# A change to a kernel

A Trainium2 kernel in Tile for eight cores. Each change is traced through the code before it is run; then its result is given, and at the end why.

## The inputs

From the reference program:

~~~python
kernel_name = 'mk_seq_preln_d1_jaxref_r8_c0f5d7'
_drawn_inputs = setup_float32
def setup_float32(seed: int=0):
    np.random.seed(seed)
    _w = jnp.asarray
    def _L0_attn_setup():
        import jax, jax.numpy as jnp
        import numpy as np
        EPS = 1e-08
        def log_g(x):
            return jnp.where(x >= 0, jnp.log(jax.nn.relu(x) + 0.5 + EPS), -jax.nn.softplus(-x) + EPS)
        key = jax.random.key(0)
        k_x, k_w = jax.random.split(key)
        B, S, D, H = (8, 512, 128, 128)
        x_t = jax.random.normal(k_x, (B, S, D), dtype=jnp.float32)
        std = np.sqrt(2.0 / (5.0 * (3 * H)))
        W = jax.random.normal(k_w, (3 * H, D), dtype=jnp.float32) * std
        return {'x_t': x_t, 'W': W}
    _L0_attn_in = _L0_attn_setup()
    def _L0_ffn_setup():
        import jax, jax.numpy as jnp
        import numpy as np
        B, S, D, E, F = (2, 256, 128, 8, 512)
        key = jax.random.key(0)
        k1, k2, k3, k4 = jax.random.split(key, 4)
        x = jax.random.normal(k1, (B, S, D), dtype=jnp.float32)
        gate_w = jax.random.normal(k2, (E, D), dtype=jnp.float32) * 0.02
        w1 = jax.random.normal(k3, (E, D, F), dtype=jnp.float32) * 0.02
        w2 = jax.random.normal(k4, (E, F, D), dtype=jnp.float32) * 0.02
        return {'x': x, 'gate_w': gate_w, 'w1': w1, 'w2': w2}
    _L0_ffn_in = _L0_ffn_setup()
    _d = {'L0_attn_x_t': _L0_attn_in['x_t'], 'L0_attn_W': _L0_attn_in['W'], 'L0_ffn_gate_w': _L0_ffn_in['gate_w'], 'L0_ffn_w1': _L0_ffn_in['w1'], 'L0_ffn_w2': _L0_ffn_in['w2']}
    _x0 = _d['L0_attn_x_t']
    _d['L0_attn_x_t'] = jax.random.normal(jax.random.fold_in(jax.random.key(0), 1), (16, 256, 128), dtype=_x0.dtype)
    del _x0
    return _d
def setup_float32(seed=0):
    import zlib
    import numpy as np
    out = dict(_drawn_inputs(seed))
    spreads = {}
    factors = {}
    for name, (base, spread) in spreads.items():
        noise = np.random.default_rng([zlib.crc32(name.encode()), seed]).standard_normal(out[name].shape)
        drawn = base * np.exp(spread * noise) if base else spread * noise
        out[name] = jnp.asarray(drawn.astype(out[name].dtype))
    for name, factor in factors.items():
        out[name] = (out[name] * factor).astype(out[name].dtype)
    return out
def setup_inputs():
    return {k: jnp.asarray(v).astype(jnp.bfloat16) for k, v in setup_float32(0).items()}
~~~

## The kernel

This version passes the check below.

~~~python
import concourse.bass as bass
from concourse import mybir
from concourse.libnrt import PhysicalAddress
from concourse.replica_groups import get_dma_mask_from_physical, logical_to_physical_core_id
AF = mybir.ActivationFunctionType
OP = mybir.AluOpType
AX = mybir.AxisListType
BF = mybir.dt.bfloat16
F16 = mybir.dt.float16
F32 = mybir.dt.float32
U32 = mybir.dt.uint32
I32 = mybir.dt.int32
ET = mybir.EngineType
B, S, D, E, F = 16, 256, 128, 8, 512
T = 4
C = 64
NS = E * C
NX = D + E + 1
LN_EPS = 1e-05
EPS = 1e-08
def mask_to_root(arm, r):
    base = arm.logical - arm.logical % 8
    node = arm.node_id_4
    return get_dma_mask_from_physical(logical_to_physical_core_id(base + r, node), logical_to_physical_core_id(base, node))
def input_shard_spec():
    return {"L0_attn_x_t": (("core_a", "core_b", "hbm"), None, None)}
def kernel(tc, ins, outs):
    nc = tc.nc
    out = outs[0]
    x_in = ins["L0_attn_x_t"]
    w_in = ins["L0_attn_W"]
    gw_in = ins["L0_ffn_gate_w"]
    w1_in = ins["L0_ffn_w1"]
    w2_in = ins["L0_ffn_w2"]
    with (
        tc.sbuf_pool(name="const", bufs=1) as cp,
        tc.sbuf_pool(name="work", bufs=4) as wp,
        tc.tile_pool(name="psa", bufs=3, space=bass.MemoryType.PSUM) as psa,
        tc.tile_pool(name="psb", bufs=2, space=bass.MemoryType.PSUM) as psb,
        tc.tile_pool(name="psr", bufs=1, space=bass.MemoryType.PSUM) as psr,
        tc.tile_pool(name="psx", bufs=2, space=bass.MemoryType.PSUM) as psx,
    ):
        x = cp.tile([128, 2, 2, D], BF, name="x")
        w = cp.tile([128, 3, D], BF, name="w")
        gw = cp.tile([E, D], BF, name="gw")
        xv = x_in[:, :, :].rearrange("b (p j) d -> b p j d", j=2)
        nc.sync.dma_start(out=x[:, 0], in_=xv[0])
        nc.scalar.dma_start(out=x[:, 1], in_=xv[1])
        nc.sync.dma_start(out=w[:], in_=w_in[:, :].rearrange("(c p) d -> p c d", p=128))
        nc.scalar.dma_start(out=gw[:], in_=gw_in[:, :])
        w1 = cp.tile([128, E, F], BF, name="w1")
        w2 = cp.tile([128, E, 4, D], BF, name="w2")
        for e in range(0, E, 4):
            nc.sync.dma_start(out=w1[:, e : e + 4], in_=w1_in[e : e + 4, :, :].rearrange("e d f -> d e f"))
            nc.sync.dma_start(out=w2[:, e : e + 4], in_=w2_in[e : e + 4, :, :].rearrange("e (p c) d -> p e c d", c=4))
        eps = cp.tile([128, 1], F32, name="eps")
        mhalf = cp.tile([128, 1], F32, name="mhalf")
        onesb = cp.tile([128, 128], BF, name="onesb")
        ident = cp.tile([128, 128], BF, name="ident")
        identh = cp.tile([128, 128], F16, name="identh")
        aug = cp.tile([128, 2, NX], F32, name="aug")
        tri = cp.tile([128, 128], BF, name="tri")
        iota8 = cp.tile([128, 2, E], F32, name="iota8")
        base = cp.tile([1, 2, E], BF, name="base")
        iotas = cp.tile([128, NS], F16, name="iotas")
        iotap = cp.tile([128, 4], F32, name="iotap")
        every = [cp.tile([128, 8, 2, D], BF, name=f"every{b}") for b in range(2)]
        nc.vector.memset(onesb[:], 1.0)
        nc.vector.memset(eps[:], LN_EPS)
        nc.vector.memset(mhalf[:], -0.5)
        for i in range(2):
            nc.vector.memset(aug[:, i, D + E : NX], (-1.0 if i == 0 else 1.0) / D)
        nc.gpsimd.affine_select(out=ident[:], in_=onesb[:], compare_op=OP.is_equal, fill=0.0, base=0,
                                pattern=[[-1, 128]], channel_multiplier=1)
        nc.gpsimd.affine_select(out=tri[:], in_=onesb[:], compare_op=OP.is_gt, fill=0.0, base=0,
                                pattern=[[1, 128]], channel_multiplier=-1)
        nc.gpsimd.iota(iota8[:], pattern=[[0, 2], [1, E]], base=0, channel_multiplier=0, allow_small_or_imprecise_dtypes=True)
        nc.gpsimd.iota(base[:], pattern=[[0, 2], [C, E]], base=0, channel_multiplier=0, allow_small_or_imprecise_dtypes=True)
        nc.gpsimd.iota(iotas[:], pattern=[[1, NS]], base=0, channel_multiplier=0, allow_small_or_imprecise_dtypes=True)
        nc.gpsimd.iota(iotap[:], pattern=[[2 * C, 4]], base=0, channel_multiplier=1, allow_small_or_imprecise_dtypes=True)
        for b in range(2):
            nc.gpsimd.memset(every[b][:].bitcast(F32), 0.0)
        nc.gpsimd.tensor_copy(aug[:, 0, 0:D], ident[:])
        nc.gpsimd.tensor_copy(identh[:], ident[:])
        wT = cp.tile([128, 3, 128], BF, name="wT")
        st = cp.tile([128, 4, 6], F32, name="st")
        mv = cp.tile([128, 4, 2], F32, name="mv")
        sd = cp.tile([128, 4], F32, name="sd")
        rs = cp.tile([128, 4], F32, name="rs")
        xn = cp.tile([128, 4, D], BF, name="xn")
        xnT = [cp.tile([128, S], BF, name=f"xnT{b}") for b in range(2)]
        sp = [cp.tile([128, 2, S], F32, name=f"sp{b}") for b in range(2)]
        dd = [cp.tile([128, S], F32, name=f"d{b}") for b in range(2)]
        gsum = cp.tile([E, 1], F32, name="gsum")
        gm = cp.tile([E, 1], F32, name="gm")
        gwc = cp.tile([E, D], F32, name="gwc")
        xr = cp.tile([128, 4, 128], F32, name="xr")
        fg = [cp.tile([128, S], F32, name=f"fg{b}") for b in range(2)]
        sh = [cp.tile([128, S], F32, name=f"sh{b}") for b in range(2)]
        gg = [cp.tile([128, S], F32, name=f"gg{b}") for b in range(2)]
        v = [cp.tile([128, S], F32, name=f"v{b}") for b in range(2)]
        hT = [cp.tile([128, S], F32, name=f"hT{b}") for b in range(2)]
        res = [cp.tile([128, 2, D], BF, name=f"res{b}") for b in range(2)]
        m8 = [cp.tile([128, 2, 8], F32, name=f"m8{b}") for b in range(2)]
        i8 = [cp.tile([128, 2, 8], U32, name=f"i8{b}") for b in range(2)]
        mask = [cp.tile([128, 2, E], BF, name=f"mask{b}") for b in range(2)]
        prod = [cp.tile([128, 2, E], F32, name=f"prod{b}") for b in range(2)]
        slot = [cp.tile([128, 2], F32, name=f"slot{b}") for b in range(2)]
        slot16 = [cp.tile([128, 2], F16, name=f"slot16{b}") for b in range(2)]
        nm = [cp.tile([128, 2], F32, name=f"nm{b}") for b in range(2)]
        st2 = [[cp.tile([128, 6], F32, name=f"st2{b}{j}") for j in range(2)] for b in range(2)]
        va = [[cp.tile([128, 2], F32, name=f"va{b}{j}") for j in range(2)] for b in range(2)]
        vs = [[cp.tile([128, 1], F32, name=f"vs{b}{j}") for j in range(2)] for b in range(2)]
        rs2 = [[cp.tile([128, 1], F32, name=f"rs2{b}{j}") for j in range(2)] for b in range(2)]
        xc = [cp.tile([128, 2, D], BF, name=f"xc{b}") for b in range(2)]
        P = [cp.tile([128, 2, NS], BF, name=f"P{b}") for b in range(2)]
        xs = [[cp.tile([128, NS // n], BF, name=f"xs{b}{i}") for i in range(n)] for b, n in ((0, 2), (1, 1))]
        srow = [cp.tile([128, S], F16, name=f"srow{b}") for b in range(2)]
        PT = [[cp.tile([128, S], BF, name=f"PT{b}{q}") for q in range(4)] for b in range(2)]
        warm = cp.tile([128, 1], F32, name="warm")
        def stats(b):
            for j in range(2):
                nc.vector.bn_stats(st[:, 2 * b + j], x[:, b, j])
        def spread(b):
            for j in range(2):
                nc.vector.bn_aggr(mv[:, 2 * b + j], st[:, 2 * b + j])
            bs = slice(2 * b, 2 * b + 2)
            nc.scalar.activation(sd[:, bs], mv[:, bs, 1], AF.Sqrt, bias=eps[:])
        def inverse(b):
            bs = slice(2 * b, 2 * b + 2)
            nc.vector.reciprocal(rs[:, bs], sd[:, bs])
        def normed(b, j, eng, pn):
            t = 2 * b + j
            eng.tensor_scalar(xn[:, t], x[:, b, j], mv[:, t, 0:1], rs[:, t : t + 1], op0=OP.subtract, op1=OP.mult)
            nc.tensor.transpose(pn[:, j], xn[:, t], ident[:])
        def gates(b, pn):
            nc.vector.tensor_copy(xnT[b][:].rearrange("d (p j) -> d j p", j=2), pn[:])
            g = psa.tile([128, 2, S], F32, tag="pa", name="gfi")
            for c in range(2):
                nc.tensor.matmul(g[:, c], lhsT=wT[:, c], rhs=xnT[b][:], start=True, stop=True)
            nc.scalar.activation(sp[b][:], g[:], AF.Softplus, scale=-1.0)
        def drive(b, gh):
            nc.vector.scalar_tensor_tensor(gg[b][:], gh[b][:], 0.5 + EPS, sh[b][:], op0=OP.add, op1=OP.max)
        def weigh(b, eng):
            eng.scalar_tensor_tensor(v[b][:], fg[b][:], 1.0, gg[b][:], op0=OP.subtract, op1=OP.mult)
        def scan(b):
            nc.vector.tensor_tensor_scan(hT[b][:], fg[b][:], v[b][:], 0.0, op0=OP.mult, op1=OP.add)
        def add_state(b):
            for j in range(2):
                hj = hT[b][:].rearrange("d (p j) -> d j p", j=2)[:, j]
                nc.tensor.matmul(x1[b][:, j], lhsT=hj, rhs=aug[:, 1], start=False, stop=j == 1)
        def peak(b):
            for j in range(2):
                nc.vector.max(m8[b][:, j], x1[b][:, j, D : D + E])
        def moments(b, j):
            nc.vector.bn_stats(st2[b][j][:], x1[b][:, j, 0:D])
        def choose(b):
            for j in range(2):
                nc.vector.max_index(i8[b][:, j], m8[b][:, j], x1[b][:, j, D : D + E])
        def variance(b, j):
            nc.vector.bn_aggr(va[b][j][:], st2[b][j][:])
        def rstd(b, j):
            nc.vector.tensor_scalar(vs[b][j][:], va[b][j][:, 1:2], LN_EPS, None, op0=OP.add)
            nc.gpsimd.tensor_tensor(rs2[b][j][:], vs[b][j][:], mhalf[:], op=OP.pow)
        def onehot(b):
            nc.vector.tensor_tensor(mask[b][:], iota8[:], i8[b][:, :, 0:1].to_broadcast([128, 2, E]), op=OP.is_equal)
        t = {}
        def rank(b):
            rk = t["rk", b] = psr.tile([128, 2, E], F32, tag="pr", name="rk")
            nc.tensor.matmul(rk[:], lhsT=onesb[0:1, :], rhs=base[:], start=True, stop=False)
            nc.tensor.matmul(rk[:, 0], lhsT=tri[:], rhs=mask[b][:, 0], start=False, stop=False)
            nc.tensor.matmul(rk[:, 1], lhsT=onesb[:], rhs=mask[b][:, 0], start=False, stop=False)
            nc.tensor.matmul(rk[:, 1], lhsT=tri[:], rhs=mask[b][:, 1], start=False, stop=True)
        def centre(b):
            nc.scalar.copy(nm[b][:], x1[b][:, :, D + E])
            for j in range(2):
                nc.scalar.activation(xc[b][:, j], x1[b][:, j, 0:D], AF.Identity, bias=nm[b][:, j : j + 1])
        def pick(b):
            nc.vector.tensor_tensor(prod[b][:], mask[b][:], t["rk", b][:], op=OP.mult)
        def place(b):
            nc.vector.tensor_reduce(slot[b][:], prod[b][:], axis=AX.X, op=OP.add)
        def place16(b):
            nc.vector.tensor_copy(slot16[b][:], slot[b][:])
        def spread_slots(b):
            psl = t["psl", b] = psr.tile([128, 2, 128], F32, tag="pr", name="psl")
            for j in range(2):
                nc.tensor.matmul(psl[:, j], lhsT=slot16[b][:, j : j + 1].to_broadcast([128, 128]), rhs=identh[:], start=True, stop=True)
        def slotrow(b):
            nc.scalar.copy(srow[b][:], t["psl", b][:].rearrange("p t q -> p (t q)"))
        def sortmat(b, j):
            nc.vector.tensor_scalar(P[b][:, j], iotas[:], slot[b][:, j : j + 1], rs2[b][j][:], op0=OP.is_equal, op1=OP.mult)
        def gather(b, j):
            k = len(xs[b])
            n = NS // k
            for i in range(k):
                if j == 0:
                    t["xs", b, i] = psa.tile([128, n], F32, tag="pa", name="pxs")
            for i in range(k):
                nc.tensor.matmul(t["xs", b, i][:], lhsT=xc[b][:, j], rhs=P[b][:, j, i * n : (i + 1) * n], start=j == 0, stop=j == 1)
        def sorted_rows(b, i, eng):
            if eng is nc.scalar:
                eng.copy(xs[b][i][:], t["xs", b, i][:])
            else:
                eng.tensor_copy(xs[b][i][:], t["xs", b, i][:])
        def unsortmat(b, q):
            nc.vector.tensor_scalar(PT[b][q][:], srow[b][:], iotap[:, q : q + 1], None, op0=OP.is_equal)
        def up(b, q):
            h = t["h", b, q] = psa.tile([128, 2, 4, C], F32, tag="pa", name="h")
            for k in range(2):
                e = 2 * q + k
                n = E // len(xs[b])
                for c in range(4):
                    nc.tensor.matmul(h[:, k, c], lhsT=w1[:, e, c::4], rhs=xs[b][e // n][:, (e % n) * C : (e % n + 1) * C],
                                     start=True, stop=True)
        def act(b, q):
            g = t["g", b, q] = wp.tile([128, 2, 4, C], BF, name="g")
            nc.scalar.activation(g[:], t["h", b, q][:], AF.Gelu)
        def down(b, q):
            o = t["o", b, q] = psb.tile([128, D], F32, tag="pb", name="o")
            for c in range(4):
                for k in range(2):
                    nc.tensor.matmul(o[k * C : (k + 1) * C], lhsT=t["g", b, q][:, k, c], rhs=w2[:, 2 * q + k, c], start=c == 0, stop=c == 3)
        def outb(b, q):
            ob = t["ob", b, q] = wp.tile([128, D], BF, name="ob")
            nc.vector.tensor_copy(ob[:], t["o", b, q][:])
        def back(b, q):
            for j in range(2):
                nc.tensor.matmul(x1[b][:, j, 0:D], lhsT=PT[b][q][:, j * 128 : (j + 1) * 128], rhs=t["ob", b, q][:],
                                 start=False, stop=q == 3 and j == 1, skip_group_check=True)
        def result(b, eng):
            if eng is nc.scalar:
                eng.copy(res[b][:], x1[b][:, :, 0:D])
            else:
                eng.tensor_copy(res[b][:], x1[b][:, :, 0:D])
        def busy(n, pool=psb, tag="pb"):
            pb = pool.tile([128, 512], F32, tag=tag, name="busy")
            for _ in range(n):
                nc.tensor.matmul(pb[:], lhsT=ident[:], rhs=x[:].rearrange("p b j d -> p (b j d)"), start=True, stop=True)
        with tc.manual_schedule(engines={ET.PE, ET.Activation, ET.DVE}):
            pxr = psx.tile([128, 4, 128], BF, tag="px", name="pxr")
            for b in range(2):
                for j in range(2):
                    nc.tensor.transpose(pxr[:, 2 * b + j], x[:, b, j], ident[:])
            pw = psr.tile([128, 3, 128], BF, tag="pr", name="pw")
            for c in range(3):
                nc.tensor.transpose(pw[:, c], w[:, c], ident[:])
            pn = [psb.tile([128, 2, 128], BF, tag="pb", name="pn") for b in range(2)]
            stats(0)
            spread(0)
            stats(1)
            nc.scalar.copy(xr[:], pxr[:])
            inverse(0)
            spread(1)
            nc.scalar.copy(wT[:], pw[:])
            normed(0, 0, nc.vector, pn[0])
            normed(0, 1, nc.vector, pn[0])
            inverse(1)
            normed(1, 0, nc.vector, pn[1])
            normed(1, 1, nc.vector, pn[1])
            gates(0, pn[0])
            gates(1, pn[1])
            nc.vector.tensor_reduce(gsum[:], gw[:], axis=AX.X, op=OP.add)
            nc.vector.tensor_scalar(gm[:], gsum[:], 1.0 / D, None, op0=OP.mult)
            nc.vector.tensor_scalar(gwc[:], gw[:], gm[:], None, op0=OP.subtract)
            gh = [psb.tile([128, S], F32, tag="pb", name="gh") for b in range(2)]
            for b in range(2):
                nc.tensor.matmul(gh[b][:], lhsT=wT[:, 2], rhs=xnT[b][:], start=True, stop=True)
            pg = psr.tile([128, E], F32, tag="pr", name="pg")
            nc.tensor.transpose(pg[:], gwc[:], aug[0:E, 0, 0:E])
            busy(1, psa, "pa")
            nc.vector.tensor_copy(aug[:, 0, D : D + E], pg[:])
            nc.vector.tensor_scalar(aug[:, 1, 0 : D + E], aug[:, 0, 0 : D + E], -1.0, None, op0=OP.mult)
            for b in range(2):
                nc.vector.tensor_tensor(dd[b][:], sp[b][:, 0], sp[b][:, 1], op=OP.subtract)
            x1 = []
            for b in range(2):
                xl = psx.tile([128, 2, NX], F32, tag="px", name="x1")
                for j in range(2):
                    nc.tensor.matmul(xl[:, j], lhsT=xr[:, 2 * b + j], rhs=aug[:, 0], start=j == 0, stop=False)
                x1.append(xl)
            for b in range(2):
                nc.scalar.activation(sh[b][:], gh[b][:], AF.Sigmoid)
            for b in range(2):
                nc.scalar.activation(fg[b][:], dd[b][:], AF.Sigmoid, scale=-1.0)
            nc.scalar.activation(warm[:], eps[:], AF.Gelu)
            drive(0, gh)
            drive(1, gh)
            weigh(0, nc.vector)
            weigh(1, nc.vector)
            scan(0)
            scan(1)
            busy(2, psa, "pa")
            add_state(0)
            add_state(1)
            plan = [
                (19.90, peak, 0), (20.06, moments, 0, 0), (20.26, choose, 0), (20.41, variance, 0, 0), (20.49, moments, 0, 1),
                (20.68, onehot, 0), (20.77, rstd, 0, 0), (20.84, variance, 0, 1), (20.91, peak, 1), (21.06, rstd, 0, 1),
                (21.13, moments, 1, 0), (21.33, choose, 1), (21.48, pick, 0), (21.56, onehot, 1), (21.70, place, 0),
                (21.78, moments, 1, 1), (21.98, sortmat, 0, 0), (22.30, sortmat, 0, 1), (22.63, place16, 0),
                (22.70, variance, 1, 0), (22.78, variance, 1, 1), (22.85, pick, 1), (22.94, rstd, 1, 0), (23.00, rstd, 1, 1),
                (23.08, place, 1), (23.28, place16, 1), (23.70, sortmat, 1, 0), (24.02, unsortmat, 0, 0), (24.20, sortmat, 1, 1),
                (24.53, unsortmat, 0, 1), (24.73, unsortmat, 0, 2), (24.92, unsortmat, 0, 3), (25.16, sorted_rows, 1, 0, nc.vector),
                (25.83, outb, 0, 0), (26.10, outb, 0, 1), (26.30, unsortmat, 1, 0), (26.50, unsortmat, 1, 1), (26.70, unsortmat, 1, 2),
                (26.90, unsortmat, 1, 3), (27.40, outb, 0, 2), (27.70, outb, 0, 3), (28.60, result, 0, nc.vector),
                (28.95, outb, 1, 0), (29.20, outb, 1, 1), (29.60, outb, 1, 2), (29.80, outb, 1, 3), (30.50, result, 1, nc.scalar),
                (20.80, centre, 0), (22.10, centre, 1), (23.10, sorted_rows, 0, 0, nc.scalar), (23.37, sorted_rows, 0, 1, nc.scalar),
                (23.64, slotrow, 0), (24.00, act, 0, 0), (24.48, act, 0, 1), (24.96, act, 0, 2), (25.45, act, 0, 3),
                (25.93, slotrow, 1), (26.47, act, 1, 0), (26.95, act, 1, 1), (28.07, act, 1, 2), (28.55, act, 1, 3),
                (19.95, busy, 1), (20.97, rank, 0), (21.30, busy, 2), (21.85, rank, 1), (22.40, gather, 0, 0), (22.78, gather, 0, 1),
                (23.04, spread_slots, 0), (23.17, busy, 1), (23.50, up, 0, 0), (23.77, up, 0, 1), (24.03, up, 0, 2), (24.30, spread_slots, 1),
                (24.43, gather, 1, 0), (24.70, gather, 1, 1), (25.00, up, 0, 3), (25.37, down, 0, 0), (25.63, down, 0, 1),
                (26.00, up, 1, 0), (26.30, back, 0, 0), (26.43, up, 1, 1), (26.70, back, 0, 1), (26.94, down, 0, 2), (27.20, down, 0, 3),
                (27.60, up, 1, 2), (27.87, up, 1, 3), (28.10, back, 0, 2), (28.25, back, 0, 3), (28.50, down, 1, 0), (28.75, down, 1, 1),
                (29.03, down, 1, 2), (29.30, down, 1, 3), (29.70, back, 1, 0), (29.80, back, 1, 1), (29.90, back, 1, 2), (30.10, back, 1, 3),
            ]
            for _, stage, *args in sorted(plan, key=lambda p: p[0]):
                stage(*args)
        with tc.collective(replica_groups=[list(range(8))], shared_outs=[every[0][:], every[1][:]], sems=2) as cc:
            sems = cc.sems
            for arm in tc.SwitchCoreId([ET.Pool], n=256):
                me = arm.logical % 8
                if me == 0:
                    total = 0
                    for r in range(1, 8):
                        total += bin(mask_to_root(arm, r)).count("1")
                    cc.wait_entry_barrier(synchronizes=[every[0][:], every[1][:]])
                    for b in range(2):
                        cc.wait_inc(sems[b], total, acquire=[every[b][:]])
                else:
                    root = PhysicalAddress.from_phys(logical_to_physical_core_id(arm.logical - me, arm.node_id_4), node_id=arm.node_id_4)
                    for b in range(2):
                        cc.remote_dma(every[b][:, me], res[b][:], remote_sem=sems[b], pid=root.pnc, routing_id=root.rid,
                                      dma_engine_mask=mask_to_root(arm, me))
        ov = out[:, :, :].rearrange("(r b) (p j) d -> b p r j d", r=8, j=2)
        for b in range(2):
            eng = nc.sync if b == 0 else nc.scalar
            eng.dma_start(out=ov[b][:, 0], in_=res[b][:])
            eng.dma_start(out=ov[b][:, 1:4], in_=every[b][:, 1:4])
            eng.dma_start(out=ov[b][:, 4:8], in_=every[b][:, 4:8])
~~~

## The check

Each version is built for the chip and then run in the instruction-level simulator with its race detector on. The run must end, and the outputs must be finite and agree with the reference within bounds. A version can fail by a data race, a semaphore race, a deadlock, NaN or inf, wrong values, a read of memory that it has not written, or a refusal by the build. The simulator fills memory that was never written with NaN and refuses most reads of bytes that still belong to an earlier tile. Tile gives a tile its slot at its first write; tiles of one tag take their slots in the order in which the code first writes them, while other ready work may be reordered; a deadlock over slots is found when the kernel is built.

## Change 1, to the kernel above

~~~diff
--- before.py
+++ after.py
@@ -117,6 +117,7 @@
         xs = [[cp.tile([128, NS // n], BF, name=f"xs{b}{i}") for i in range(n)] for b, n in ((0, 2), (1, 1))]
         srow = [cp.tile([128, S], F16, name=f"srow{b}") for b in range(2)]
         PT = [[cp.tile([128, S], BF, name=f"PT{b}{q}") for q in range(4)] for b in range(2)]
+        most = cp.tile([1, 1], I32, name="most")
         warm = cp.tile([128, 1], F32, name="warm")
         def stats(b):
             for j in range(2):
@@ -166,17 +167,21 @@
             nc.vector.tensor_tensor(mask[b][:], iota8[:], i8[b][:, :, 0:1].to_broadcast([128, 2, E]), op=OP.is_equal)
         t = {}
         def rank(b):
-            rk = t["rk", b] = psr.tile([128, 2, E], F32, tag="pr", name="rk")
-            nc.tensor.matmul(rk[:], lhsT=onesb[0:1, :], rhs=base[:], start=True, stop=False)
+            rk = t["rk", b] = psr.tile([128, 4, E], F32, tag="pr", name="rk")
+            nc.tensor.matmul(rk[:, 0:2], lhsT=onesb[0:1, :], rhs=base[:], start=True, stop=False)
             nc.tensor.matmul(rk[:, 0], lhsT=tri[:], rhs=mask[b][:, 0], start=False, stop=False)
             nc.tensor.matmul(rk[:, 1], lhsT=onesb[:], rhs=mask[b][:, 0], start=False, stop=False)
-            nc.tensor.matmul(rk[:, 1], lhsT=tri[:], rhs=mask[b][:, 1], start=False, stop=True)
+            nc.tensor.matmul(rk[:, 1], lhsT=tri[:], rhs=mask[b][:, 1], start=False, stop=b == 0)
+            if b == 1:
+                for i in range(2):
+                    for j in range(2):
+                        nc.tensor.matmul(rk[:, 2 + i], lhsT=onesb[:], rhs=mask[i][:, j], start=False, stop=i + j == 2)
         def centre(b):
             nc.scalar.copy(nm[b][:], x1[b][:, :, D + E])
             for j in range(2):
                 nc.scalar.activation(xc[b][:, j], x1[b][:, j, 0:D], AF.Identity, bias=nm[b][:, j : j + 1])
         def pick(b):
-            nc.vector.tensor_tensor(prod[b][:], mask[b][:], t["rk", b][:], op=OP.mult)
+            nc.vector.tensor_tensor(prod[b][:], mask[b][:], t["rk", b][:, 0:2], op=OP.mult)
         def place(b):
             nc.vector.tensor_reduce(slot[b][:], prod[b][:], axis=AX.X, op=OP.add)
         def place16(b):
@@ -232,6 +237,39 @@
                 eng.copy(res[b][:], x1[b][:, :, 0:D])
             else:
                 eng.tensor_copy(res[b][:], x1[b][:, :, 0:D])
+        def largest():
+            nc.vector.tensor_reduce(most[:], t["rk", 1][0:1, 2:4].rearrange("p b e -> p (b e)"), axis=AX.X, op=OP.max)
+        def every_expert():
+            xa = cp.tile([128, 4, D], BF, name="xa")
+            xaT = cp.tile([128, 4, 128], BF, name="xaT")
+            mf = cp.tile([128, 4, E], F32, name="mf")
+            acc = cp.tile([128, 4, D], F32, name="acc")
+            for b in range(2):
+                for j in range(2):
+                    u = 2 * b + j
+                    nc.tensor.matmul(x1[b][:, j], lhsT=xr[:, u], rhs=aug[:, 0], start=j == 0, stop=False)
+                add_state(b)
+                nc.vector.tensor_copy(acc[:, 2 * b : 2 * b + 2], x1[b][:, :, 0:D])
+                nc.vector.tensor_copy(mf[:, 2 * b : 2 * b + 2], mask[b][:])
+                for j in range(2):
+                    u = 2 * b + j
+                    nc.vector.tensor_scalar(xa[:, u], xc[b][:, j], rs2[b][j][:], None, op0=OP.mult)
+                    pa = psb.tile([128, 128], BF, tag="pb", name="pa")
+                    nc.tensor.transpose(pa[:], xa[:, u], ident[:])
+                    nc.vector.tensor_copy(xaT[:, u], pa[:])
+            for e in range(E):
+                ga = wp.tile([128, 4, 4, 128], BF, name="ga")
+                for c in range(4):
+                    ha = psa.tile([128, 4, 128], F32, tag="pa", name="ha")
+                    nc.tensor.matmul(ha[:], lhsT=w1[:, e, c::4], rhs=xaT[:], start=True, stop=True)
+                    nc.scalar.activation(ga[:, c], ha[:], AF.Gelu)
+                for u in range(4):
+                    oa = psb.tile([128, D], F32, tag="pb", name="oa")
+                    for c in range(4):
+                        nc.tensor.matmul(oa[:], lhsT=ga[:, c, u], rhs=w2[:, e, c], start=c == 0, stop=c == 3)
+                    nc.vector.scalar_tensor_tensor(acc[:, u], oa[:], mf[:, u, e : e + 1], acc[:, u], op0=OP.mult, op1=OP.add)
+            for b in range(2):
+                nc.vector.tensor_copy(x1[b][:, :, 0:D], acc[:, 2 * b : 2 * b + 2])
         def busy(n, pool=psb, tag="pb"):
             pb = pool.tile([128, 512], F32, tag=tag, name="busy")
             for _ in range(n):
@@ -301,8 +339,8 @@
                 (23.08, place, 1), (23.28, place16, 1), (23.70, sortmat, 1, 0), (24.02, unsortmat, 0, 0), (24.20, sortmat, 1, 1),
                 (24.53, unsortmat, 0, 1), (24.73, unsortmat, 0, 2), (24.92, unsortmat, 0, 3), (25.16, sorted_rows, 1, 0, nc.vector),
                 (25.83, outb, 0, 0), (26.10, outb, 0, 1), (26.30, unsortmat, 1, 0), (26.50, unsortmat, 1, 1), (26.70, unsortmat, 1, 2),
-                (26.90, unsortmat, 1, 3), (27.40, outb, 0, 2), (27.70, outb, 0, 3), (28.60, result, 0, nc.vector),
-                (28.95, outb, 1, 0), (29.20, outb, 1, 1), (29.60, outb, 1, 2), (29.80, outb, 1, 3), (30.50, result, 1, nc.scalar),
+                (26.90, unsortmat, 1, 3), (27.40, outb, 0, 2), (27.70, outb, 0, 3), (23.32, largest),
+                (28.95, outb, 1, 0), (29.20, outb, 1, 1), (29.60, outb, 1, 2), (29.80, outb, 1, 3),
                 (20.80, centre, 0), (22.10, centre, 1), (23.10, sorted_rows, 0, 0, nc.scalar), (23.37, sorted_rows, 0, 1, nc.scalar),
                 (23.64, slotrow, 0), (24.00, act, 0, 0), (24.48, act, 0, 1), (24.96, act, 0, 2), (25.45, act, 0, 3),
                 (25.93, slotrow, 1), (26.47, act, 1, 0), (26.95, act, 1, 1), (28.07, act, 1, 2), (28.55, act, 1, 3),
@@ -315,6 +353,11 @@
             ]
             for _, stage, *args in sorted(plan, key=lambda p: p[0]):
                 stage(*args)
+            n = nc.values_load(most[0:1, 0:1], engines=[ET.PE, ET.Activation, ET.DVE], min_val=0, max_val=S)
+            with tc.If(n > C, preferred_fallthrough_block=False):
+                every_expert()
+            result(0, nc.vector)
+            result(1, nc.scalar)
         with tc.collective(replica_groups=[list(range(8))], shared_outs=[every[0][:], every[1][:]], sems=2) as cc:
             sems = cc.sems
             for arm in tc.SwitchCoreId([ET.Pool], n=256):
~~~

### Trace

1. The diff, hunk by hunk.
 - Hunk 1: new `most`, [1,1] int32 in `cp` (bufs=1).
 - Hunk 2: `rk` grows to [128,4,E] in `psr`, tag "pr", one slot. The first matmul goes to `rk[:, 0:2]`. The fourth matmul's stop becomes `b == 0`. For b=1, four matmuls go to columns 2 and 3. `pick` reads `[:, 0:2]`.
 - Hunk 3: `largest` reduces `rk(1)` into `most`. `every_expert` adds `xa`, `xaT`, `mf`, `acc` (`cp`), `ga` (`wp`), `pa` and `oa` (tag "pb"), and `ha` (tag "pa"). It rewrites `x1`.
 - Hunk 4: both `result` entries leave the plan, and `largest` enters at 23.32.
 - Hunk 5: `values_load` on three engines, `tc.If(n > C)`, then the two `result` calls.

2. `rk` accumulation. The tile is 4·8·4 = 128 bytes, inside one 2 KiB bank. For b=1 the first matmul (start=True) writes 64 bytes in all four quadrants. The Trainium skill's PSUM page says such a matmul clears the written-bits of the whole bank in the quadrants it writes, so columns 2 and 3 have clear bits. i=0, j=0 on `rk[:, 2]` overwrites and sets bits; i=0, j=1 adds. i=1, j=0 on `rk[:, 3]` overwrites; i=1, j=1 adds. `stop=i + j == 2` is true only at i=j=1, the last matmul. The values are the counts of sequence 0 and sequence 1 over 256 tokens, equal in every partition because lhsT is all ones. Columns 0 and 1 keep their bits and data, since none of the four sets start.

3. Does a group check refuse start=False on columns that the start matmul did not name? `x1` is built that way: `start=j == 0` covers only `xl[:, 0]`, `xl[:, 1]` comes with start=False, and the stop is only at j == 1 in `add_state`. The semantics rest on the bank-wide clear of step 2. For b=0 columns 2 and 3 are neither written nor read: `pick(0)` takes `0:2`, and `largest` uses `t["rk", 1]` only.

4. Sources of the new matmuls. `mask[0]` is written by `onehot` at 20.68 and `mask[1]` at 21.56; `rank(1)` is at 21.85. Operands are bf16 [128,128] by [128,8], the kind the old matmuls take. The names exist before the read.

5. The single "pr" slot. Can `psl(0)` take it while `largest` still needs `rk(1)`? In sorted order: `rank(1)` 21.85, `pick(1)` 22.85, `spread_slots(0)` 23.04, `largest` 23.32. So the next tile's first write is written in the code before the old tile's last read. A release depends on all accessors, so PE waits at `psl(0)` for `largest` on DVE. A cycle needs some DVE entry before 23.32 to need PE work at or after 23.04.

6. DVE entries up to `largest`:
 - `sortmat(0,*)` needs `slot[0]` and `rs2` from Pool.
 - `place16(0)` needs `slot[0]`.
 - `variance` and `rstd` on b=1 need `x1[1]`, from `add_state(1)` before the plan.
 - `pick(1)` needs `rk(1)` at 21.85.
 - `place(1)` and `place16(1)` need `prod[1]` and `slot[1]`.

 None needs `psl`, `up` or a later gather. `rstd` on Pool waits only on `vs`. ACT before 23.32 has `centre` and `sorted_rows(0,0)`, whose gathers are at 22.40 and 22.78. DVE therefore reaches `largest`, the slot frees, and PE continues. No cycle on per-engine order. It would be one only if the schedule fixed a single order across engines; the manual schedule's code is not printed.

7. The rest of the slot chain. `slotrow(0)` at 23.64 releases `psl(0)` before `psl(1)` at 24.30. The PE delay also holds `busy` and `up(0,0)`, which only shifts time. The "pa" and "pb" orders are unchanged up to the branch.

8. `largest` operands. Input is PSUM [1,2,8] flattened to [1,16], contiguous fp32, a single PSUM input, on VectorE. Output is SBUF int32 [1,1] at partition 0, so the PSUM write-dtype rule does not apply. Values are at most 256, exact in fp32 and in the conversion. The operation is max, not an accumulation that loses precision. `most` is written before `values_load` reads it, and Tile orders that through the tile's history. The range 0 to S=256 holds.

9. The branch. The body uses `nc.tensor`, `nc.vector` and `nc.scalar` only, and the register is loaded on PE, Activation and DVE, so each engine with instructions inside has the value. DMA, Pool and Sync have no instruction inside. Whether the builder takes a `tc.If` inside the manual schedule is not shown; language support for runtime `If` blocks exists.

10. Space for body tiles. `ga` is 4·4·128·2 = 4096 bytes times 4 slots, 16 KiB. `xa` and `xaT` take 1 KiB each, `acc` 2 KiB, `mf` 128 bytes. The older tiles are about 80 KiB (`w1`, `w2`, `every` 8 KiB each, the scan buffers about 20 KiB, `sp` 8 KiB), against about 208 usable. PSUM: `ha` is 4·128·4 = 2048 bytes, exactly one bank; `oa` and `pa` are smaller. Pools stay at 3+2+1+2 = 8 banks.

11. Can the body block on slots? For e=0, `ha` c=0..2 take three slots, and c=3 waits for the Gelu of c=0 on ACT, which precedes anything that depends on c=3. `oa` u=2 waits for the DVE update of u=0. `ga` e=4 waits for the matmuls of e=0. At entry the earlier "pb" tiles are released by `outb(1,2)` and `outb(1,3)`. All waits point backward.

12. Body data. `x1[b]` restarts with start=True at j=0, clearing the bank. j=1 overwrites, then `add_state` adds `hT`, which is still intact. `acc` thus holds the residual. `xa` = `xc`·`rs2`, transposed in bf16 and copied out. `ha` is [F chunk, 4·128 tokens]; `ga[:, c, u]` is [128 hidden, 128 tokens] against `w2[:, e, c]`, giving [tokens, D]. The hidden index 4p+c matches both `w1[:, e, c::4]` and `w2`'s `(p c)`. `mf` is a fp32 [128,1] scalar, and the update has one PSUM input. The copy back to `x1` is fp32. Either branch yields the layer's output.

13. Moved `result`. Each reads `x1[b][:, :, 0:D]` after `back(b,3)` and after the branch; DVE and ACT read different `x1` banks. `res` is still written in full before the remote and output DMAs. `n` is a fresh local; the helpers' `n` are their own.

14. Weighing. The riskiest new access is the late read of `rk(1)` in `largest` across `psl(0)`'s first write in a one-slot tag. It closes on `(23.32, largest)` standing behind only DVE work that needs PE up to 21.85. The remaining doubt lies in unprinted builder handling of the branch and that slot inversion. The forecast is that the version runs and agrees; if not, the likeliest failure is a build-time slot deadlock, then a refusal.

Verdict before the run: it passes the check (chance of passing: 73 in 100).

### Result

The version passed the check.

## Why change 1 passed

A near version deadlocked:

~~~text
concourse.bass_interp.DeadlockException: Deadlock detected!
Tile pc_423 (needed by I-424, InstMatmult from kernel.py::240) is waiting for a slot of tag 'pr' of pool 'psr' (bufs=1); all of that tag's slots are held by psl_415.
If the tiles on a line above must be live at the same time, raise bufs= for their tag or give some of them another tag.
Core 0, ins I-425, InstMatmult from kernel.py::240 deadlocked waiting for instruction I-424, InstMatmult from kernel.py::240 to start in instruction I-425
Core 0, ins I-426, InstMatmult from kernel.py::240 deadlocked waiting for instruction I-425, InstMatmult from kernel.py::240 to start in instruction I-426
[cut]
~~~

From that version to this one (the hunks that bear on the fault; one other is left out):

~~~diff
--- before.py
+++ after.py
@@ -168,9 +168,13 @@
         t = {}
         def rank(b):
-            rk = t["rk", b] = psr.tile([128, 2, E], F32, tag="pr", name="rk")
-            nc.tensor.matmul(rk[:], lhsT=onesb[0:1, :], rhs=base[:], start=True, stop=False)
+            rk = t["rk", b] = psr.tile([128, 4, E], F32, tag="pr", name="rk")
+            nc.tensor.matmul(rk[:, 0:2], lhsT=onesb[0:1, :], rhs=base[:], start=True, stop=False)
             nc.tensor.matmul(rk[:, 0], lhsT=tri[:], rhs=mask[b][:, 0], start=False, stop=False)
             nc.tensor.matmul(rk[:, 1], lhsT=onesb[:], rhs=mask[b][:, 0], start=False, stop=False)
-            nc.tensor.matmul(rk[:, 1], lhsT=tri[:], rhs=mask[b][:, 1], start=False, stop=True)
+            nc.tensor.matmul(rk[:, 1], lhsT=tri[:], rhs=mask[b][:, 1], start=False, stop=b == 0)
+            if b == 1:
+                for i in range(2):
+                    for j in range(2):
+                        nc.tensor.matmul(rk[:, 2 + i], lhsT=onesb[:], rhs=mask[i][:, j], start=False, stop=i + j == 2)
         def centre(b):
             nc.scalar.copy(nm[b][:], x1[b][:, :, D + E])
@@ -234,11 +238,6 @@
             else:
                 eng.tensor_copy(res[b][:], x1[b][:, :, 0:D])
-        def census():
-            pc = t["pc"] = psr.tile([1, 2, E], F32, tag="pr", name="pc")
-            for b in range(2):
-                for j in range(2):
-                    nc.tensor.matmul(pc[:, b], lhsT=onesb[:, 0:1], rhs=mask[b][:, j], start=b + j == 0, stop=b + j == 2)
         def largest():
-            nc.vector.tensor_reduce(most[:], t["pc"][:].rearrange("p b e -> p (b e)"), axis=AX.X, op=OP.max)
+            nc.vector.tensor_reduce(most[:], t["rk", 1][0:1, 2:4].rearrange("p b e -> p (b e)"), axis=AX.X, op=OP.max)
         def every_expert():
             xa = cp.tile([128, 4, D], BF, name="xa")
@@ -341,5 +340,5 @@
                 (24.53, unsortmat, 0, 1), (24.73, unsortmat, 0, 2), (24.92, unsortmat, 0, 3), (25.16, sorted_rows, 1, 0, nc.vector),
                 (25.83, outb, 0, 0), (26.10, outb, 0, 1), (26.30, unsortmat, 1, 0), (26.50, unsortmat, 1, 1), (26.70, unsortmat, 1, 2),
-                (26.90, unsortmat, 1, 3), (27.40, outb, 0, 2), (27.70, outb, 0, 3), (25.75, largest),
+                (26.90, unsortmat, 1, 3), (27.40, outb, 0, 2), (27.70, outb, 0, 3), (23.32, largest),
                 (28.95, outb, 1, 0), (29.20, outb, 1, 1), (29.60, outb, 1, 2), (29.80, outb, 1, 3),
                 (20.80, centre, 0), (22.10, centre, 1), (23.10, sorted_rows, 0, 0, nc.scalar), (23.37, sorted_rows, 0, 1, nc.scalar),
@@ -347,5 +346,5 @@
                 (25.93, slotrow, 1), (26.47, act, 1, 0), (26.95, act, 1, 1), (28.07, act, 1, 2), (28.55, act, 1, 3),
                 (19.95, busy, 1), (20.97, rank, 0), (21.30, busy, 2), (21.85, rank, 1), (22.40, gather, 0, 0), (22.78, gather, 0, 1),
-                (23.04, spread_slots, 0), (23.17, busy, 1), (23.50, up, 0, 0), (23.77, up, 0, 1), (24.03, up, 0, 2), (24.30, spread_slots, 1), (24.55, census),
+                (23.04, spread_slots, 0), (23.17, busy, 1), (23.50, up, 0, 0), (23.77, up, 0, 1), (24.03, up, 0, 2), (24.30, spread_slots, 1),
                 (24.43, gather, 1, 0), (24.70, gather, 1, 1), (25.00, up, 0, 3), (25.37, down, 0, 0), (25.63, down, 0, 1),
                 (26.00, up, 1, 0), (26.30, back, 0, 0), (26.43, up, 1, 1), (26.70, back, 0, 1), (26.94, down, 0, 2), (27.20, down, 0, 3),
~~~

The easiest break is the single slot of tag "pr" in `psr` (bufs=1). After `pw` and `pg`, the tiles of that tag are first written in the order `rk(0)`, `rk(1)`, `psl(0)`, `psl(1)`, and each first write on PE waits for the last reader of the tile before it.

Here the counts sit in columns 2 and 3 of `rk(1)`, so no tile is added to the tag. `(23.32, largest)` becomes a reader that `psl(0)` at 23.04 must wait for. DVE reaches it needing PE only up to `rank(1)` at 21.85, so the slot frees. `psl(1)` at 24.30 then waits for `slotrow(0)` at 23.64, which stands before any `act`.

The near version gave the counts their own tile, `pc`, in the same tag, with `(24.55, census)`. Its message names pc_423 waiting and psl_415 as holder. That is `psl(1)`, the tile of the tag written just before `pc`, and its reader is `slotrow(1)` at 25.93. On ACT that stands behind `act(0,3)` at 25.45, which needs `up(0,3)` at 25.00, and on PE `up(0,3)` stands behind census. That closes a cycle.

That tiles of one tag are first written in the code's order is stated under the check, and the single slot (`bufs=1`) is in the message; the times come from the plan. The counts are sound in `rk(1)` because `start=True` on `rk[:, 0:2]` clears the bits of the whole bank in the quadrants written, as the Trainium skill's PSUM page states, so columns 2 and 3 start by overwriting.

On a chip. No chip run of this version is shown, and a pass in the simulator leaves that open.

The trace in hindsight. The forecast was right. Steps 5 and 6 decided it: the slot wait of `psl(0)` on `largest`, followed back to `rank(1)` at 21.85.

False is part of step 10: "`sp` 8 KiB" should be 4 KiB, since each `sp` is 2·256·4 = 2048 bytes and there are two. "the scan buffers about 20 KiB" should be 12 KiB: `dd`, `fg`, `sh`, `gg`, `v` and `hT`, two each of 1 KiB. The total of "about 80 KiB" is therefore too high as well: the older tiles come to about 70 KiB. The space conclusion is unaffected.

The result settles two doubts the trace left open on unprinted builder code: that the build takes the slot order of step 5, and that it takes the `tc.If` of step 9. Step 3 rested on how `x1` is already built. A pass does not show that the branch body was entered; step 12 remains not run if it was not.

To carry over. When a change adds a tile or a later reader to a one-slot PSUM tag in a hand-ordered schedule, follow the previous tile's last reader back through its engine's queue, and check that nothing ahead of it needs work queued behind the new first write.
